# A change to a kernel

A Trainium2 kernel in raw Bass. Each change is traced through the code before it is run; then its result is given, and at the end why.

## The inputs

From the reference program:

~~~python
kernel_name = 'mk_decoder_preln_d1_seqx_r4_1d4873'
~~~

The reference program's inputs, by name, type and shape:

~~~text
x: float32 [8, 256, 256]
ctx_1024: float32 [8, 256, 256]
L0_attn_W_K: float32 [256, 256]
L0_attn_W_V: float32 [256, 256]
L0_attn_W1: float32 [64, 256]
L0_attn_W2: float32 [256, 64]
L0_attn_m1: float32 [64, 256]
L0_attn_m2: float32 [256, 64]
L0_xattn_Wq: float32 [256, 256]
L0_xattn_bq: float32 [256]
L0_xattn_Wk: float32 [256, 256]
L0_xattn_bk: float32 [256]
L0_xattn_Wv: float32 [256, 256]
L0_xattn_bv: float32 [256]
L0_ffn_Wqkv: float32 [6, 256, 3072]
L0_ffn_q_scale: float32 [6, 64]
L0_ffn_k_scale: float32 [6, 64]
L0_ffn_Wo: float32 [6, 1024, 256]
L0_ffn_ln_g: float32 [6, 256]
L0_ffn_ln_b: float32 [6, 256]
L0_ffn_W1: float32 [6, 256, 1364]
L0_ffn_b1: float32 [6, 1364]
L0_ffn_W2: float32 [6, 682, 256]
L0_ffn_b2: float32 [6, 256]
~~~

## The kernel

This version passes the check below. Parts that the changes do not touch are left out, as marked.

~~~python
import concourse.bass as bass
from concourse import mybir
from contextlib import ExitStack
FP32 = mybir.dt.float32
FP32R = mybir.dt.float32r
ALU = mybir.AluOpType
ACT = mybir.ActivationFunctionType
AXIS_X = mybir.AxisListType.X
P = 128
BATCH, TOKENS, DIM = 8, 256, 256
TILES = TOKENS // P
HALVES = DIM // P
MEMORY = 64
DEPTH, HEADS, HEAD_DIM, WINDOW = 6, 16, 64, 64
INNER = HEADS * HEAD_DIM
FFN = int(DIM * 4 * 2 / 3)
FFN_TILES = (FFN + P - 1) // P
FFN_REST = FFN - (FFN_TILES - 1) * P
QK_SCALE = 8.0
EPS = 1e-5
NORM_FLOOR = 1e-24
MASKED = 1e30
STEPS = DEPTH * BATCH
PAIRS = HEADS // 2
GROUPS = 2
GROUP_HEADS = HEADS // GROUPS
GROUP = GROUP_HEADS * HEAD_DIM
QUAD_HEADS = 4
W1_COLS = 2 * FFN
W1_PAD = FFN_TILES * P - FFN
BAND = TILES * P
FILLS = 22
DVE_READS = 2
ROTATIONS = 8
WIDE_FILLS = 7
WEIGHT_PIECES = (6, 6, 4, 3, 3, 3)
LAYER_PIECES = sum(WEIGHT_PIECES)
PIECES_UPTO = [sum(WEIGHT_PIECES[:blk]) for blk in range(len(WEIGHT_PIECES) + 1)]
WEIGHT_LOADS = (32, 64, 80, 112, 112, 144)
SCHEDULE = {
    0: [("unit", 1, 0)],
    1: [("rotate", 1, 0), ("unit", 1, 1), ("rotate", 1, 1), ("unit", 1, 2)],
    2: [("unit", 1, 3), ("rotate", 1, 2), ("turn", 1, 0)],
    3: [("rotate", 1, 3), ("project_out", 0), ("turn", 1, 1)],
    4: [("project_out", 1), ("turn", 1, 2), ("add_out",)],
    5: [("unit", 1, 4)],
    6: [("turn", 1, 3), ("unit", 1, 5), ("norm_stats",), ("input",)],
    7: [("unit", 0, 0), ("norm_apply",)],
    8: [("rotate", 0, 0), ("norm_turn",)],
    9: [("unit", 0, 1), ("gate", 0), ("rotate", 0, 1), ("unit", 0, 2), ("gate", 1), ("unit", 0, 3), ("gate", 2)],
    10: [("rotate", 0, 2), ("turn", 0, 0)],
    11: [("value", 0), ("rotate", 0, 3), ("turn", 0, 1), ("unit", 0, 4), ("low", 0)],
    12: [("value", 1), ("down", 0), ("turn", 0, 2), ("low", 1)],
    13: [("value", 2), ("down", 1), ("turn", 0, 3), ("low", 2)],
    14: [("down", 2)],
    15: [("unit", 0, 5), ("residual",)],
}
SPLITS = {
    "projections": {0: [(0, 0), (0, 1)], 3: [(0, 2), (0, 3)], 4: [(0, 4), (0, 5)],
                    8: [(1, 0)], 9: [(1, 1)], 11: [(1, 2)], 12: [(1, 3)], 13: [(1, 4)], 14: [(1, 5)]},
    "ffn": {7: [(2, 0), (2, 1)], 8: [(2, 2), (2, 3)], 11: [(3, 0), (3, 1)], 12: [(3, 2)], 13: [(4, 0), (4, 1)],
            14: [(4, 2), (5, 0)], 15: [(5, 1), (5, 2)]},
}
TABLES_TICK = 6
SHIFT_WIDE = 112
UNIT_AT, TRANSPOSE_AT = [{}, {}], [{}, {}]
for _tick in range(HEADS):
    for _item in SCHEDULE[_tick]:
        if _item[0] in ("unit", "turn"):
            _g, _u = _item[1:]
            (UNIT_AT if _item[0] == "unit" else TRANSPOSE_AT)[_g][_u] = len(UNIT_AT[_g]) + len(TRANSPOSE_AT[_g]) + 1
def wait(eng, semaphore, value):
    if not isinstance(value, int) or value > 0:
        eng.wait_ge(semaphore, value)
def wait_apart(eng, semaphore, value, passed):
    eng.wait_ge(semaphore, value)
    eng.sem_inc(passed, 1)
class Slot:
    def __init__(self, n, layer=0, attend=True, ffn=True, late=True, early=True,
                 late_layer=None, early_layer=None, switch=None, next_batch=None, ffn_batch=None):
        self.n, self.layer, self.attend, self.ffn, self.late, self.early = n, layer, attend, ffn, late, early
        self.late_layer = layer if late_layer is None else late_layer
        self.early_layer = layer if early_layer is None else early_layer
        self.switch = switch
        self.last = isinstance(layer, int) and layer == DEPTH - 1
        self.next_batch, self.ffn_batch = next_batch, ffn_batch
    def head(self, t, lag):
        if isinstance(self.n, int) and HEADS * self.n + t - lag < 0:
            return None
        if not self.attend and t >= lag:
            return None
        return HEADS * self.n + t - lag
    def dense(self, t):
        for item in SCHEDULE[t]:
            kind = item[0]
            if kind in ("unit", "rotate", "turn"):
                if (self.late if item[1] else self.early):
                    yield item
            elif kind == "input":
                if self.early:
                    yield item
            elif self.ffn:
                yield item
    def splits(self, t):
        return SPLITS.get(self.switch, {}).get(t, [])
def run_slots(eng, slot, before_layer=None):
    slot(Slot(-1, attend=False, ffn=False, late=False, next_batch=0))
    slot(Slot(0, ffn=False, next_batch=1))
    with eng.Fori(0, DEPTH - 1) as layer:
        if before_layer:
            before_layer(layer)
        with eng.Fori(1, BATCH - 1) as b:
            slot(Slot(layer * BATCH + b, layer, next_batch=b + 1, ffn_batch=b - 1))
        slot(Slot(layer * BATCH + (BATCH - 1), layer, early_layer=layer + 1, switch="projections",
                  next_batch=0, ffn_batch=BATCH - 2))
        slot(Slot(layer * BATCH + BATCH, layer, late_layer=layer + 1, early_layer=layer + 1,
                  switch="ffn", next_batch=1, ffn_batch=BATCH - 1))
    last = DEPTH - 1
    with eng.Fori(1, BATCH - 1) as b:
        slot(Slot(last * BATCH + b, last, next_batch=b + 1, ffn_batch=b - 1))
    slot(Slot(STEPS - 1, last, early=False, ffn_batch=BATCH - 2))
    slot(Slot(STEPS, last, attend=False, late=False, early=False, ffn_batch=BATCH - 1))
class Weights:
    STAGING = HALVES * 3 * GROUP
    def __init__(self, nc, ctx, D):
        def two(name, shape):
            return [ctx.enter_context(nc.sbuf_tensor(f"{name}{part}", shape, FP32R)) for part in range(2)]
        self.D = D
        self.qkv = two("w_qkv", [P, HALVES, 3, GROUPS, GROUP])
        self.out = two("w_out", [P, PAIRS, DIM])
        self.up_flat = two("w_up", [P, HALVES * W1_COLS + W1_PAD])
        self.up = [part[:, 0:HALVES * W1_COLS].rearrange("p (k n) -> p k n", k=HALVES) for part in self.up_flat]
        self.down = two("w_down", [P, FFN_TILES, DIM])
        self.staging = ctx.enter_context(nc.sbuf_tensor("staging", [P, self.STAGING], FP32))
        self.loaded, self.high, self.low = (ctx.enter_context(nc.semaphore(name)) for name in ("w_loaded", "w_high", "w_low"))
    def staged(self, blk):
        if blk < 2:
            return self.staging[:].rearrange("p (k c n) -> p k c n", k=HALVES, c=3)
        if blk == 2:
            return self.staging[:, 0:PAIRS * DIM].rearrange("p (k n) -> p k n", k=PAIRS)
        if blk == 5:
            return self.staging[:, 0:FFN_TILES * DIM].rearrange("p (k n) -> p k n", k=FFN_TILES)
        at = 0 if blk == 3 else self.STAGING - HALVES * FFN
        return self.staging[:, at:at + HALVES * FFN].rearrange("p (k n) -> p k n", k=HALVES)
    def split_views(self, blk):
        s = self.staged(blk)
        if blk < 2:
            return [[(s[:, k, c], self.qkv[0][:, k, c, blk, :], self.qkv[1][:, k, c, blk, :])] for k in range(HALVES) for c in range(3)]
        if blk == 2:
            return [[(s[:, k:k + 2], self.out[0][:, k:k + 2], self.out[1][:, k:k + 2])] for k in range(0, PAIRS, 2)]
        if blk < 5:
            pieces = []
            for a in range(0, FFN, 2 * P):
                b = min(a + 2 * P, FFN)
                at = FFN if blk == 3 else 0
                pieces.append([(s[:, :, a:b], self.up[0][:, :, at + a:at + b], self.up[1][:, :, at + a:at + b])])
            return pieces
        pieces = [[(s[:, k:k + 2], self.down[0][:, k:k + 2], self.down[1][:, k:k + 2])] for k in (0, 2)]
        return pieces + [[(s[0:rows, k], self.down[0][0:rows, k], self.down[1][0:rows, k])
                          for k, rows in ((FFN_TILES - 2, P), (FFN_TILES - 1, FFN_REST))]]
    def stage(self, sp, blk, layer):
        if blk != 4:
            wait(sp, self.low, layer * LAYER_PIECES + PIECES_UPTO[4 if blk == 5 else blk])
        dst = self.staged(blk)
        if blk < 2:
            src = self.D["w_qkv"][layer].rearrange("(k p) (c g n) -> k p c g n", p=P, c=3, g=GROUPS)
            for k in range(HALVES):
                sp.dma_start(dst[:, k], src[k, :, :, blk, :]).then_inc(self.loaded, 16)
        elif blk == 2:
            sp.dma_start(dst, self.D["w_out"][layer].rearrange("(k p) n -> p k n", p=P)).then_inc(self.loaded, 16)
        elif blk < 5:
            cols = slice(FFN, 2 * FFN) if blk == 3 else slice(0, FFN)
            sp.dma_start(dst, self.D["w_up"][layer][:, cols].rearrange("(k p) n -> p k n", p=P)).then_inc(self.loaded, 16)
        else:
            full = (FFN_TILES - 1) * P
            sp.dma_start(dst[:, 0:FFN_TILES - 1],
                         self.D["w_down"][layer][0:full, :].rearrange("(k p) n -> p k n", p=P)).then_inc(self.loaded, 16)
            sp.dma_start(dst[0:FFN_REST, FFN_TILES - 1], self.D["w_down"][layer][full:FFN, :]).then_inc(self.loaded, 16)
    def split_high(self, act, blk, piece, layer):
        act.wait_ge(self.loaded, layer * WEIGHT_LOADS[-1] + WEIGHT_LOADS[blk])
        for raw, high, _ in self.split_views(blk)[piece]:
            last = act.copy(high, raw)
        last.then_inc(self.high, 1)
    def split_low(self, dve, blk, piece, layer):
        dve.wait_ge(self.high, layer * LAYER_PIECES + PIECES_UPTO[blk] + piece + 1)
        for raw, high, low in self.split_views(blk)[piece]:
            last = dve.tensor_tensor(low, raw, high.bitcast(FP32), ALU.subtract)
        last.then_inc(self.low, 1)
def front(nc, T, D, W):
    with ExitStack() as ctx:
        def sb(name, shape, dt=FP32):
            return ctx.enter_context(nc.sbuf_tensor(name, shape, dt))
        def sem(name):
            return ctx.enter_context(nc.semaphore(name))
        QUAD = 4
        wk_mem = sb("wk_mem", [P, HALVES, DIM])
        w1t_mem = sb("w1t_mem", [P, HALVES, MEMORY])
        hidden_w = sb("hidden_w", [P, HALVES, MEMORY])
        w2t_mem = sb("w2t_mem", [MEMORY, DIM])
        wq = sb("wq_cross", [P, HALVES, DIM])
        wk = sb("wk_cross", [P, HALVES, DIM])
        wv = sb("wv_cross", [P, HALVES, DIM])
        bqk = sb("bqk", [P, 2 * HALVES])
        bv = sb("bv", [P, DIM])
        x = [sb(f"x{k}", [P, TILES, DIM]) for k in range(BATCH)]
        xn = [sb(f"xn{j}", [P, TILES, DIM]) for j in range(QUAD)]
        xnT = [sb(f"xnT{j}", [P, HALVES, TOKENS]) for j in range(QUAD)]
        ctxT = [sb(f"ctxT{j}", [P, HALVES, TOKENS]) for j in range(QUAD)]
        hidT = [sb(f"hidT{j}", [MEMORY, TOKENS]) for j in range(QUAD)]
        qT = [sb(f"fqT{j}", [P, HALVES, TOKENS]) for j in range(QUAD)]
        y = qT
# ... lines 212 to 222 left out
        bank = [[ctx.enter_context(nc.psum_tensor(f"fb{j}{i}", [P, 2, DIM], FP32)) for i in range(2)]
# ... lines 224 to 242 left out
        QUADS = BATCH // QUAD
        def as_tiles(seq):
            return seq.rearrange("(t p) d -> p t d", p=P)
        LN_ORDER = [(0, 0), (0, 1), (1, 0), (0, 2), (1, 1), (1, 2)]
        def ln_index(i, s, j):
            return LN_ORDER.index((i, s)) * QUAD + j
# ... lines 249 to 259 left out
            def load_context(k):
                sp.dma_start(ctxT[k % QUAD][:], D["ctxT"][k].rearrange("(k p) t -> p k t", p=P)).then_inc(ctx_in, 16)
# ... lines 262 to 284 left out
        def _(pe):
# ... lines 286 to 291 left out
            pe.wait_ge(folded, 1)
            def turn(i, s, j):
                pe.wait_ge(normed, ln_index(i, s, j) + 1)
                for h in range(HALVES):
                    for t in range(TILES):
                        last = pe.transpose(bank[j][0][:, h, t * P:(t + 1) * P], xn[j][:, t, h * P:(h + 1) * P], ident[:])
                last.then_inc(turned, 1)
            for i in range(QUADS):
                for j in range(QUAD):
                    turn(i, 0, j)
                for j in range(QUAD):
                    pe.wait_ge(turned_out, (i * 2 + 0) * QUAD + j + 1)
# ... lines 304 to 320 left out
                for j in range(QUAD):
                    turn(i, 1, j)
                for j in range(QUAD):
                    pe.wait_ge(k_out, i * QUAD + j + 1)
# ... lines 325 to 420 left out
                    for t in range(TILES):
                        last = dve.bn_stats(st[j][:, t, :], x[i * QUAD + j][:, t, :])
                    last.then_inc(stats, 1)
                    if j > 0:
                        aggregate(i, s, j - 1)
                aggregate(i, s, QUAD - 1)
                for j in range(QUAD):
                    dve.wait_ge(root, ln_index(i, s, j) + 1)
                    for t in range(TILES):
                        last = dve.tensor_scalar((y if s == 2 else xn)[j][:, t, :], x[i * QUAD + j][:, t, :], mv[j][:, t, 0:1], rstd[j][:, t:t + 1],
                                                 ALU.subtract, ALU.mult)
                    last.then_inc(normed, 1)
            def aggregate(i, s, j):
                wait_apart(dve, stats, ln_index(i, s, j) + 1, passed)
                for t in range(TILES):
                    last = dve.bn_aggr(mv[j][:, t, :], st[j][:, t, :])
                last.then_inc(moments, 1)
            for i in range(QUADS):
                if i == 0:
                    layer_norm(0, 0, lambda j: dve.wait_ge(x_in[0], QUAD * 16))
                for j in range(QUAD):
                    dve.wait_ge(read_ready, i * QUAD + j + 1)
                    dve.tensor_tensor(x[i * QUAD + j][:], bank[j][0][:], x[i * QUAD + j][:], ALU.add).then_inc(read_added, 1)
                layer_norm(i, 1, lambda j: dve.wait_ge(read_added, i * QUAD + j + 1))
                for j in range(QUAD):
                    dve.wait_ge(kv_ready, i * (2 * QUAD) + QUAD + j + 1)
                    dve.tensor_tensor(v[j][:], bank[j][1][:], bv[:].unsqueeze(1).broadcast_to([P, TILES, DIM]),
                                      ALU.add).then_inc(v_out, 1)
                for j in range(QUAD):
                    k = i * QUAD + j
                    dve.wait_ge(score_ready, k + 1)
                    dve.tensor_reduce(mx[j][:], bank[j][1][:], AXIS_X, ALU.max).then_inc(top, 1)
                    dve.wait_ge(top, k + 1)
                    dve.tensor_scalar(nb[j][:], mx[j][:], -(DIM ** -0.5), None, ALU.mult).then_inc(shift, 1)
                for j in range(QUAD):
                    dve.wait_ge(probs, i * QUAD + j + 1)
                    dve.reciprocal(rs[j][:], sm[j][:]).then_inc(inverse, 1)
                for j in range(QUAD):
                    k = i * QUAD + j
                    dve.wait_ge(cross_ready, k + 1)
                    dve.wait_ge(inverse, k + 1)
                    for t in range(TILES):
                        last = dve.scalar_tensor_tensor(x[k][:, t, :], bank[j][1][:, t, :], rs[j][:, t:t + 1],
                                                        x[k][:, t, :], ALU.mult, ALU.add)
                    last.then_inc(cross_added, 1)
                if i == 0:
                    layer_norm(1, 0, lambda j: dve.wait_ge(x_in[1], QUAD * 16))
                layer_norm(i, 2, lambda j: dve.wait_ge(cross_added, i * QUAD + j + 1))
def layers(nc, T, D, W):
    with ExitStack() as ctx:
        def sb(name, shape, dt=FP32):
            return ctx.enter_context(nc.sbuf_tensor(name, shape, dt))
        def sem(name):
            return ctx.enter_context(nc.semaphore(name))
        w_qkv, w_out, w_up, w_down = W.qkv, W.out, W.up_flat, W.down
        params = sb("params", [P, 2 * FFN_TILES + 2 * HALVES])
        b_down = sb("b_down", [P, DIM])
        qk_scales = sb("qk_scales", [P, 2, 2, HEAD_DIM // 2])
        tables = sb("tables", [P, 4, TILES, HEAD_DIM])
        y_in = sb("y_in", [P, TILES, DIM])
        xT = [sb(f"xT{s}", [P, HALVES, TOKENS + 2], FP32R) for s in range(2)]
        sums_sq = sb("sums_sq", [P, 4, GROUP_HEADS])
        inv_norm = sb("inv_norm", [P, 2, GROUP_HEADS])
        query_scale = sb("query_scale", [P, TILES, HEADS])
        with_cos = sb("with_cos", [P, 4, GROUP])
        with_sin = sb("with_sin", [P, 4, GROUP])
        qT = sb("qT", [P, PAIRS, TOKENS])
        kT = sb("kT", [P, PAIRS, TOKENS])
        v = sb("v", [P, TILES, INNER])
        v_mid = sb("v_mid", [P, INNER])
        shift = sb("shift", [P, QUAD_HEADS, TILES])
        sums = sb("sums", [P, 4, TILES])
        inv_sums = sb("inv_sums", [P, 4, TILES])
        probs = sb("probs", [P, 4, BAND])
        probsT = sb("probsT", [P, QUAD_HEADS, BAND])
        oT = [sb(f"oT{s}", [P, PAIRS, TOKENS], FP32R) for s in range(2)]
        res = sb("res", [P, TILES, DIM])
        ln_stats = sb("ln_stats", [P, TILES, HALVES, 6])
        ln_mv = sb("ln_mv", [P, TILES, 2])
        ln_rstd = sb("ln_rstd", [P, TILES])
        xn = sb("xn", [P, TILES, DIM])
        xnT = [sb(f"nT{s}", [P, HALVES, TOKENS], FP32R) for s in range(2)]
        gates = sb("gates", [P, FFN_TILES, TOKENS])
        hT = [sb(f"hT{s}", [P, 2, TOKENS], FP32R) for s in range(2)]
        project = [ctx.enter_context(nc.psum_tensor(f"project{i}", [P, GROUP], FP32)) for i in range(2)]
        score = [ctx.enter_context(nc.psum_tensor(f"score{i}", [P, GROUP], FP32)) for i in range(2)]
        turned = ctx.enter_context(nc.psum_tensor("turned", [P, GROUP], FP32))
        mix = ctx.enter_context(nc.psum_tensor("mix", [P, 2, TOKENS], FP32))
        wide = ctx.enter_context(nc.psum_tensor("wide", [P, 2, TOKENS], FP32))
        acc = ctx.enter_context(nc.psum_tensor("acc", [P, TILES, DIM], FP32))
        w_low = W.low
        params_loaded, scales_loaded, tables_built = sem("params_loaded"), sem("scales_loaded"), sem("tables_built")
        cleared, mid_loaded = sem("cleared"), sem("mid_loaded")
        y_loaded, res_loaded, y_stored = sem("y_loaded"), sem("res_loaded"), sem("y_stored")
        filled, act_read, dve_read = sem("filled"), sem("act_read"), sem("dve_read")
        squares_summed, floored, parts_ready = sem("squares_summed"), sem("floored"), sem("parts_ready")
        rotated, pool_step, tables_loaded, row_cleared = sem("rotated"), sem("pool_step"), sem("tables_loaded"), sem("row_cleared")
        scores_ready, scores_masked, exp_done = sem("scores_ready"), sem("scores_masked"), sem("exp_done")
        sums_inverted, probs_scaled = sem("sums_inverted"), sem("probs_scaled")
        probs_turned, probsT_copied, mixed = sem("probs_turned"), sem("probsT_copied"), sem("mixed")
        out_high, out_split = sem("out_high"), sem("out_split")
        attn_projected, acc_read, shifted = sem("attn_projected"), sem("acc_read"), sem("shifted")
        ln_stated, ln_moments, ln_root, ln_done = sem("ln_stated"), sem("ln_moments"), sem("ln_root"), sem("ln_done")
        ln_floor = sem("ln_floor")
        wide_filled, wide_read = sem("wide_filled"), sem("wide_read")
        xn_high, xn_low = sem("xn_high"), sem("xn_low")
        h_high, h_low, h_used, res_ready = sem("h_high"), sem("h_low"), sem("h_used"), sem("res_ready")
        x2_loaded, bias_added, x2_added = sem("x2_loaded"), sem("bias_added"), sem("x2_added")
        passed = sem("passed")
        block = ctx.enter_context(nc.Block())
        ident, mask, half = T["ident"], T["mask"], T["half"]
        def as_tiles(seq):
            return seq.rearrange("(t p) d -> p t d", p=P)
        def unit_fill(m, g, u):
            return m * FILLS + (2 + 10 * g + UNIT_AT[g][u])
        def turn_fill(m, g, u):
            return m * FILLS + (2 + 10 * g + TRANSPOSE_AT[g][u])
        def rotation(m, g, u):
            return m * ROTATIONS + (4 * g + u + 1)
        def last_use(blk, piece, layer):
            m = layer * BATCH
            return [(filled, m * FILLS - FILLS + (2 + UNIT_AT[0][5])), (filled, m * FILLS - FILLS + (12 + UNIT_AT[1][5])),
                    (attn_projected, m), (wide_filled, m * WIDE_FILLS - WIDE_FILLS + 2 + piece),
                    (wide_filled, m * WIDE_FILLS - WIDE_FILLS + 5 + piece), (h_used, m * 3 - 3 + piece + 1 + 1)][blk]
        @block.sync
        def _(sp):
            def load_tables(layer):
                wait(sp, parts_ready, layer * (BATCH * ROTATIONS))
                sp.dma_start(tables[:], D["rope"]).then_inc(tables_loaded, 16)
            def load_scales(layer):
                wait(sp, tables_built, layer)
                sp.dma_start(qk_scales[:], D["qk_scales"][layer].rearrange("(a b c) -> a b c", a=2, b=2).unsqueeze(0)
                             .broadcast_to([P, 2, 2, HEAD_DIM // 2])).then_inc(scales_loaded, 16)
            def load_mid(m, g):
                sp.wait_ge(act_read, unit_fill(m, g, 5))
                cols = slice(g * GROUP, (g + 1) * GROUP)
                sp.dma_start(v_mid[0:WINDOW, cols], v[WINDOW:P, 0, cols]).then_inc(mid_loaded, 16)
                sp.dma_start(v_mid[WINDOW:P, cols], v[0:WINDOW, 1, cols]).then_inc(mid_loaded, 16)
            def load_params(layer):
                wait(sp, acc_read, layer * (2 * BATCH) + 1)
                sp.dma_start(params[:], D["params"][layer]).then_inc(params_loaded, 16)
                sp.dma_start(b_down[:], D["b_down"][layer].unsqueeze(0).broadcast_to([P, DIM])).then_inc(params_loaded, 16)
            def slot(s):
                n = s.n
                f = n - 1
                if s.early:
                    wait(sp, filled, n * FILLS + 2)
                    sp.dma_start(y_in[:], as_tiles(D["y"][s.next_batch])).then_inc(y_loaded, 16)
                if isinstance(n, int) and n == -1:
                    load_tables(0)
                    load_scales(0)
                    load_params(0)
                if s.ffn:
                    wait(sp, y_stored, f * 16 + 1)
                    sp.dma_start(res[:], as_tiles(D["y"][s.ffn_batch])).then_inc(res_loaded, 16)
                if s.switch == "projections":
                    load_tables(s.layer + 1)
                if s.ffn:
                    wait(sp, acc_read, f * 2 + 1 + 1)
                    if s.last:
                        sp.wait_ge(res_ready, f)
                    else:
                        wait(sp, xn_low, f + 1)
                    sp.dma_start(xn[1:SHIFT_WIDE + 1, :, P:DIM], res[0:SHIFT_WIDE, :, P:DIM]).then_inc(shifted, 16)
                    sp.dma_start(xn[SHIFT_WIDE + 1:P, :, P:DIM], res[SHIFT_WIDE:P - 1, :, P:DIM]).then_inc(shifted, 16)
                    sp.dma_start(xn[0:1, 1, P:DIM], res[P - 1:P, 0, P:DIM]).then_inc(shifted, 16)
                if s.late:
                    load_mid(n, 1)
                if s.switch == "projections":
                    W.stage(sp, 1, s.layer + 1)
                    W.stage(sp, 2, s.layer + 1)
                if s.switch == "ffn":
                    W.stage(sp, 3, s.layer + 1)
                    W.stage(sp, 4, s.layer + 1)
                    W.stage(sp, 5, s.layer + 1)
                if s.ffn and s.last:
                    sp.wait_ge(xn_low, f + 1 + 1)
                    sp.dma_start(xn[:], as_tiles(D["x2"][s.ffn_batch])).then_inc(x2_loaded, 16)
                if s.early:
                    load_mid(n + 1, 0)
                if s.ffn:
                    wait(sp, acc_read, f * 2 + 2 + 1)
                    sp.dma_start(as_tiles(D["out" if s.last else "y"][s.ffn_batch]), res[:]).then_inc(y_stored, 16)
                if s.switch == "ffn":
                    load_params(s.layer + 1)
            def before_layer(layer):
                W.stage(sp, 0, layer + 1)
                load_scales(layer + 1)
            sp.sem_inc(y_stored, 1)
            run_slots(sp, slot, before_layer)
            sp.wait_ge(y_stored, STEPS * 16 + 1)
        @block.tensor
        def _(pe):
            PASSES = ((0, 0), (1, 0), (0, 1))
            def bank_free(x, m):
                y = x - 2
                step = m
                if y <= 0:
                    y, step = y + FILLS, m - 1
                if isinstance(step, int) and step < 0:
                    return
                wait(pe, act_read, step * FILLS + y)
                if y <= DVE_READS:
                    wait(pe, dve_read, step * DVE_READS + y)
            def dense(s, item):
                n, kind = s.n, item[0]
                f = n - 1
                if kind == "input":
                    m = n + 1
                    pe.wait_ge(y_loaded, m * 16 + 16)
                    for h in range(HALVES):
                        bank_free(h + 1, m)
                        for t in range(TILES):
                            last = pe.transpose(project[h][:, t * P:(t + 1) * P], y_in[:, t, h * P:(h + 1) * P], ident[:])
                        last.then_inc(filled, 1)
                elif kind == "unit":
                    g, u = item[1:]
                    m = n if g else n + 1
                    c, t = (u % 2, u // 2) if u < 4 else (2, u - 4)
                    if u == 0:
                        pe.wait_ge(w_low, (s.late_layer if g else s.early_layer) * LAYER_PIECES + PIECES_UPTO[g + 1])
                        if g == 0:
                            pe.wait_ge(act_read, m * FILLS + 2)
                            pe.wait_ge(dve_read, m * DVE_READS + 2)
                    x = 2 + 10 * g + UNIT_AT[g][u]
                    bank_free(x, m)
                    for h in range(HALVES):
                        for a, w in PASSES:
                            last = pe.matmul(project[(x - 1) % 2][:], xT[a][:, h, t * P:(t + 1) * P], w_qkv[w][:, h, c, g, :],
                                             start=(h == 0 and (a, w) == PASSES[0]), stop=(h == HALVES - 1 and (a, w) == PASSES[-1]))
                    last.then_inc(filled, 1)
                elif kind == "turn":
                    g, u = item[1:]
                    m = n if g else n + 1
                    x = 2 + 10 * g + TRANSPOSE_AT[g][u]
                    pe.wait_ge(rotated if u % 2 else parts_ready, rotation(m, g, u))
                    bank_free(x, m)
                    bank = project[(x - 1) % 2]
                    for p in range(4):
                        cols = slice(p * P, (p + 1) * P)
                        if u % 2:
                            last = pe.transpose(bank[:, cols], with_cos[:, u, cols], ident[:])
                        else:
                            pe.matmul(bank[:, cols], with_cos[:, u, cols], ident[:], start=True, stop=False, is_transpose=True)
                            last = pe.matmul(bank[:, cols], with_sin[:, u, cols], ident[:], start=False, stop=True, is_transpose=True)
                    last.then_inc(filled, 1)
                elif kind == "project_out":
                    t = item[1]
                    if t == 0:
                        pe.wait_ge(w_low, s.layer * LAYER_PIECES + PIECES_UPTO[3])
                        pe.wait_ge(out_split, f * PAIRS + PAIRS)
                        wait(pe, acc_read, f * 2 + 1)
                    for p in range(PAIRS):
                        for a, w in PASSES:
                            last = pe.matmul(acc[:, t, :], oT[a][:, p, t * P:(t + 1) * P], w_out[w][:, p, :],
                                             start=(p == 0 and (a, w) == PASSES[0]), stop=(p == PAIRS - 1 and (a, w) == PASSES[-1]))
                    if t == TILES - 1:
                        last.then_inc(attn_projected, 1)
                elif kind == "norm_turn":
                    pe.wait_ge(ln_done, f + 1)
                    wait(pe, wide_read, f * WIDE_FILLS + 1)
                    for h in range(HALVES):
                        for t in range(TILES):
                            last = pe.transpose(wide[:, h, t * P:(t + 1) * P], xn[:, t, h * P:(h + 1) * P], ident[:])
                    last.then_inc(wide_filled, 1)
                elif kind in ("gate", "value"):
                    i = item[1]
                    x = 2 + i if kind == "gate" else 5 + i
                    if x == 2:
                        pe.wait_ge(w_low, s.layer * LAYER_PIECES + PIECES_UPTO[5])
                        pe.wait_ge(xn_low, f + 1 + 1)
                    pe.wait_ge(wide_read, f * WIDE_FILLS + x - 1 + 1)
                    for k in range(2):
                        col = (2 * i + k) * P + (FFN if kind == "gate" else 0)
                        for h in range(HALVES):
                            for a, w in PASSES:
                                last = pe.matmul(wide[:, k, :], w_up[w][:, h * W1_COLS + col:h * W1_COLS + col + P], xnT[a][:, h, :],
                                                 start=(h == 0 and (a, w) == PASSES[0]), stop=(h == HALVES - 1 and (a, w) == PASSES[-1]))
                    last.then_inc(wide_filled, 1)
                elif kind == "down":
                    i = item[1]
                    if i == 0:
                        pe.wait_ge(w_low, s.layer * LAYER_PIECES + PIECES_UPTO[6])
                        pe.wait_ge(acc_read, f * 2 + 1 + 1)
                    pe.wait_ge(h_low, f * 3 + i + 1 + 1)
                    for k in range(2):
                        j = 2 * i + k
                        rows = P if j < FFN_TILES - 1 else FFN_REST
                        for t in range(TILES):
                            for a, w in PASSES:
                                last = pe.matmul(acc[:, t, :], hT[a][0:rows, k, t * P:(t + 1) * P], w_down[w][0:rows, j, :],
                                                 start=(j == 0 and t == 0 and (a, w) == PASSES[0]),
                                                 stop=(j == FFN_TILES - 1 and (a, w) == PASSES[-1]), skip_group_check=True)
                    last.then_inc(h_used, 1)
            sides = [slice(HEAD_DIM * side, HEAD_DIM * side + HEAD_DIM) for side in range(2)]
            def quad_scores(s, t, H):
                if t % GROUP_HEADS == 0:
                    pe.wait_ge(act_read, turn_fill(s.n, t // GROUP_HEADS, 3))
                wait(pe, scores_masked, H)
                pe.sem_inc(passed, 1)
                for k in range(QUAD_HEADS // 2):
                    pair = t // 2 + k
                    for w, first in enumerate((0, 0, WINDOW, P)):
                        for side, rows in enumerate(sides):
                            at = k * BAND + (w // 2) * P
                            last = pe.matmul(score[side][sides[w % 2], at:at + P], qT[rows, pair, w * WINDOW:(w + 1) * WINDOW],
                                             kT[rows, pair, first:first + P], start=True, stop=True)
                            if w == 3:
                                last.then_inc(scores_ready, 1)
            def turn_pair(k, H):
                pe.wait_ge(probs_scaled, H + 2)
                wait(pe, probsT_copied, H)
                for side in range(2):
                    pr = probs[:, k + side, :]
                    for i in range(TILES):
                        last = pe.transpose(turned[:, (TILES * side + i) * P:(TILES * side + i + 1) * P], pr[:, i * P:(i + 1) * P], ident[:])
                    last.then_inc(probs_turned, 1)
            def quad_mix(n, t, H, Q):
                if t % GROUP_HEADS == 0:
                    pe.wait_ge(act_read, unit_fill(n, t // GROUP_HEADS, 5))
                    pe.wait_ge(mid_loaded, n * 64 + 32 * (t // GROUP_HEADS) + 32)
                pe.wait_ge(probsT_copied, H + QUAD_HEADS)
# ... lines 743 to 769 left out
        def _(act):
            def dense(s, item):
                n, kind = s.n, item[0]
                f = n - 1
                if kind == "input":
                    m = n + 1
                    for h in range(HALVES):
                        act.wait_ge(filled, m * FILLS + h + 1)
                        act.copy(xT[0][:, h, h:h + TOKENS], project[h][:, 0:TOKENS]).then_inc(act_read, 1)
                elif kind == "unit":
                    g, u = item[1:]
                    m = n if g else n + 1
# ... lines 782 to 790 left out
                    else:
                        wait(act, mixed, m * HEADS - HEADS + GROUP_HEADS * (g + 1) if not (isinstance(m, int) and m == 0) else 0)
                        act.copy(v[:, u - 4, g * GROUP:(g + 1) * GROUP], bank[:]).then_inc(act_read, 1)
                elif kind == "turn":
                    g, u = item[1:]
                    m = n if g else n + 1
# ... lines 797 to 800 left out
                    act.copy(dst, bank[:].rearrange("p (a b) -> p a b", a=4)).then_inc(act_read, 1)
                elif kind == "norm_turn":
                    act.wait_ge(wide_filled, f * WIDE_FILLS + 1)
                    act.wait_ge(params_loaded, s.layer * 32 + 32)
# ... lines 805 to 810 left out
                    act.copy(xnT[0][:], xn[:]).then_inc(xn_high, 1)
                elif kind == "gate":
                    i = item[1]
                    act.wait_ge(wide_filled, f * WIDE_FILLS + 2 + i)
# ... lines 815 to 820 left out
                    last.then_inc(wide_read, 1)
                elif kind == "value":
                    i = item[1]
                    act.wait_ge(wide_read, f * WIDE_FILLS + 5 + i + 1)
# ... lines 825 to 830 left out
            def slot(s):
                if isinstance(s.n, int) and s.n == -1:
                    act.wait_ge(cleared, 2)
                for t in range(HEADS):
                    q = t % QUAD_HEADS
                    k = 2 * (q % 2)
                    H = s.head(t, q)
# ... lines 838 to 849 left out
                    H = s.head(t, 4)
# ... lines 851 to 863 left out
        def _(pool):
# ... lines 865 to 867 left out
            def dense(s, item):
                n, kind = s.n, item[0]
                f = n - 1
                if kind == "rotate":
                    g, u = item[1:]
                    m = n if g else n + 1
# ... lines 874 to 880 left out
                    else:
# ... lines 882 to 886 left out
                        pool.tensor_tensor(view, view, inv_norm[:, u // 2, :].unsqueeze(2).broadcast_to([P, GROUP_HEADS, HEAD_DIM]),
                                           ALU.mult).then_inc(rotated, 1)
                elif kind == "norm_stats":
                    wait_apart(pool, ln_moments, f + 1, passed)
                    pool.tensor_scalar(ln_mv[:, :, 1], ln_mv[:, :, 1], EPS, None, ALU.add).then_inc(ln_floor, 1)
                    pool.wait_ge(ln_floor, f + 1)
                    pool.tensor_tensor(ln_rstd[:], ln_mv[:, :, 1], half[:, 0:TILES], ALU.pow).then_inc(ln_root, 1)
                elif kind == "norm_turn":
                    wait_apart(pool, xn_low, f + 1 + 1, passed)
                    if not s.last:
# ... lines 897 to 910 left out
            def slot(s):
                for t in range(HEADS):
                    for item in s.dense(t):
                        dense(s, item)
            run_slots(pool, slot)
        @block.vector
        def _(dve):
            def build_tables(layer):
                dve.wait_ge(scales_loaded, layer * 16 + 16)
                dve.wait_ge(tables_loaded, layer * 16 + 16)
                for part in range(2):
                    scale = qk_scales[:, part].unsqueeze(1).broadcast_to([P, TILES, 2, HEAD_DIM // 2])
                    for k, sc in ((0, scale), (1, scale[:, :, ::-1, :])):
                        last = dve.tensor_tensor(tables[:, 2 * part + k].rearrange("p t (a b) -> p t a b", a=2),
                                                 tables[:, 2 * part + k].rearrange("p t (a b) -> p t a b", a=2), sc, ALU.mult)
                last.then_inc(tables_built, 1)
                dve.wait_ge(tables_built, layer + 1)
            def dense(s, item):
                n, kind = s.n, item[0]
                f = n - 1
                if kind == "input":
                    m = n + 1
                    for h in range(HALVES):
                        dve.wait_ge(act_read, m * FILLS + h + 1)
                        dve.tensor_tensor(xT[1][:, h, h:h + TOKENS], project[h][:, 0:TOKENS], xT[0][:, h, h:h + TOKENS].bitcast(FP32),
                                          ALU.subtract).then_inc(dve_read, 1)
                elif kind == "rotate":
                    g, u = item[1:]
                    m = n if g else n + 1
# ... lines 940 to 942 left out
                    def heads(ap):
                        return ap.rearrange("p (h a b) -> p h a b", h=GROUP_HEADS, a=2)
                    def table(k):
                        return tables[:, k, t, :].rearrange("p (a b) -> p a b", a=2).unsqueeze(1)\
                            .broadcast_to([P, GROUP_HEADS, 2, HEAD_DIM // 2])
# ... lines 948 to 954 left out
                    dve.tensor_tensor(heads(with_cos[:, u, :]), heads(with_cos[:, u, :]), table(2 * c), ALU.mult).then_inc(parts_ready, 1)
                elif kind == "add_out":
                    dve.wait_ge(attn_projected, f + 1)
                    dve.wait_ge(res_loaded, f * 16 + 16)
                    dve.tensor_tensor(res[:], acc[:], res[:], ALU.add).then_inc(acc_read, 1)
                elif kind == "norm_stats":
                    dve.wait_ge(shifted, f * 48 + 48)
                    dve.wait_ge(row_cleared, f + 1)
# ... lines 963 to 970 left out
                    last.then_inc(ln_moments, 1)
                elif kind == "norm_apply":
                    dve.wait_ge(ln_root, f + 1)
                    for t in range(TILES):
# ... lines 975 to 977 left out
                    last.then_inc(ln_done, 1)
                elif kind == "norm_turn":
                    dve.wait_ge(xn_high, f + 1)
                    dve.tensor_tensor(xnT[1][:], xn[:], xnT[0][:].bitcast(FP32), ALU.subtract).then_inc(xn_low, 1)
                elif kind == "value":
                    i = item[1]
                    dve.wait_ge(wide_filled, f * WIDE_FILLS + 5 + i)
# ... lines 985 to 992 left out
                    last.then_inc(wide_read, 1)
                elif kind == "low":
                    i = item[1]
                    dve.wait_ge(h_high, f * 3 + i + 1)
                    if i < 2:
                        dve.tensor_tensor(hT[1][:], gates[:, 2 * i:2 * i + 2, :], hT[0][:].bitcast(FP32), ALU.subtract).then_inc(h_low, 1)
                    else:
                        dve.tensor_tensor(hT[1][:, 0, :], gates[:, 4, :], hT[0][:, 0, :].bitcast(FP32), ALU.subtract)
                        dve.tensor_tensor(hT[1][0:FFN_REST, 1, :], gates[0:FFN_REST, 5, :], hT[0][0:FFN_REST, 1, :].bitcast(FP32),
                                          ALU.subtract).then_inc(h_low, 1)
                elif kind == "residual":
                    dve.wait_ge(h_used, f * 3 + 3 + 1)
                    dve.wait_ge(res_ready, f + 1)
                    dve.tensor_tensor(res[:], acc[:], res[:], ALU.add).then_inc(acc_read, 1)
            def slot(s):
                if isinstance(s.n, int) and s.n == -1:
                    build_tables(0)
                for t in range(HEADS):
                    q = t % QUAD_HEADS
                    H = s.head(t, q)
# ... lines 1013 to 1042 left out
                    for blk, piece in s.splits(t):
                        W.split_low(dve, blk, piece, s.layer + 1)
                    if s.switch == "projections" and t == TABLES_TICK:
                        build_tables(s.layer + 1)
            for semaphore in (acc_read, xn_low, wide_read, h_low):
                dve.sem_inc(semaphore, 1)
            run_slots(dve, slot)
def decoder_kernel(nc, D):
    with ExitStack() as ctx:
        T = {
            "ident": ctx.enter_context(nc.sbuf_tensor("ident", [P, P], FP32)),
            "mask": ctx.enter_context(nc.sbuf_tensor("mask", [P, BAND], FP32)),
            "half": ctx.enter_context(nc.sbuf_tensor("half", [P, GROUP_HEADS], FP32)),
        }
        W = Weights(nc, ctx, D)
        front(nc, T, D, W)
        layers(nc, T, D, W)
# ... lines 1060 to 1080 left out
def kernel(**inputs):
# ... lines 1082 to 1085 left out
    def columns(rows):
        tiles = (rows.shape[1] + P - 1) // P
        padded = np.zeros((rows.shape[0], tiles * P), rows.dtype)
        padded[:, :rows.shape[1]] = rows
        return padded.reshape(rows.shape[0], tiles, P).transpose(0, 2, 1)
# ... lines 1091 to 1114 left out
    D = {name: nc.dram_tensor(f"in_{name}", v.shape, mybir.dt.from_np(v.dtype), kind="ExternalInput").ap()
         for name, v in arrays.items()}
    D["out"] = nc.dram_tensor("out", (BATCH, TOKENS, DIM), FP32, kind="ExternalOutput").ap()
    for name in ("x2", "y"):
        D[name] = nc.dram_tensor(f"{name}_scratch", (BATCH, TOKENS, DIM), FP32, kind="Internal").ap()
# ... lines 1120 to 1123 left out
~~~

## The check

Each version is built for the chip and then run in the instruction-level simulator with its race detector on. The run must end, and the outputs must be finite and agree with the reference within bounds. A version can fail by a data race, a semaphore race, a deadlock, NaN or inf, wrong values, a read of memory that it has not written, or a refusal by the build. The simulator fills memory that was never written with NaN and refuses most reads of bytes that still belong to an earlier tile.

## Change 1, to the kernel above

~~~diff
--- before.py
+++ after.py
@@ -39,21 +39,21 @@
 WEIGHT_LOADS = (32, 64, 80, 112, 112, 144)
 SCHEDULE = {
     0: [("unit", 1, 0)],
-    1: [("rotate", 1, 0), ("unit", 1, 1), ("rotate", 1, 1), ("unit", 1, 2)],
-    2: [("unit", 1, 3), ("rotate", 1, 2), ("turn", 1, 0)],
-    3: [("rotate", 1, 3), ("project_out", 0), ("turn", 1, 1)],
-    4: [("project_out", 1), ("turn", 1, 2), ("add_out",)],
-    5: [("unit", 1, 4)],
-    6: [("turn", 1, 3), ("unit", 1, 5), ("norm_stats",), ("input",)],
-    7: [("unit", 0, 0), ("norm_apply",)],
-    8: [("rotate", 0, 0), ("norm_turn",)],
-    9: [("unit", 0, 1), ("gate", 0), ("rotate", 0, 1), ("unit", 0, 2), ("gate", 1), ("unit", 0, 3), ("gate", 2)],
-    10: [("rotate", 0, 2), ("turn", 0, 0)],
-    11: [("value", 0), ("rotate", 0, 3), ("turn", 0, 1), ("unit", 0, 4), ("low", 0)],
-    12: [("value", 1), ("down", 0), ("turn", 0, 2), ("low", 1)],
-    13: [("value", 2), ("down", 1), ("turn", 0, 3), ("low", 2)],
-    14: [("down", 2)],
-    15: [("unit", 0, 5), ("residual",)],
+    1: [("unit", 1, 1), ("rotate", 1, 0), ("project_out", 0)],
+    2: [("rotate", 1, 1), ("project_out", 1), ("unit", 1, 2)],
+    3: [("add_out",), ("rotate", 1, 2), ("unit", 1, 3), ("turn", 1, 0)],
+    4: [("norm_stats",), ("rotate", 1, 3), ("turn", 1, 1)],
+    5: [("unit", 1, 4), ("norm_apply",), ("unit", 1, 5), ("turn", 1, 2)],
+    6: [("norm_turn",), ("turn", 1, 3), ("input",), ("unit", 0, 0)],
+    7: [("gate", 0), ("unit", 0, 1), ("gate", 1), ("rotate", 0, 0), ("gate", 2)],
+    8: [("rotate", 0, 1), ("unit", 0, 2)],
+    9: [("value", 0), ("unit", 0, 3)],
+    10: [("rotate", 0, 2), ("value", 1), ("turn", 0, 0), ("low", 0)],
+    11: [("down", 0), ("value", 2), ("rotate", 0, 3), ("turn", 0, 1), ("low", 1)],
+    12: [("low", 2), ("turn", 0, 2)],
+    13: [("down", 1), ("unit", 0, 4)],
+    14: [("down", 2), ("turn", 0, 3), ("unit", 0, 5)],
+    15: [("residual",)],
 }
 SPLITS = {
     "projections": {0: [(0, 0), (0, 1)], 3: [(0, 2), (0, 3)], 4: [(0, 4), (0, 5)],
~~~

### Trace

1. The single hunk rewrites `SCHEDULE` ticks 1 to 15.
- The FFN chain moves earlier: project_out 3,4→1,2; add_out 4→3; norm_stats 6→4; norm_apply 7→5; norm_turn 8→6; gates 9→7; values 11,12,13→9,10,11; lows→10,11,12; downs 12,13,14→11,13,14.
- Group 1: (1,4) and (1,5) both sit at tick 5, before turn(1,2). Group 0: unit(0,0) 7→6, unit(0,1) 9→7, rotate(0,0) 8→7, unit(0,4) 11→13, unit(0,5) 15→14.
- `UNIT_AT` and `TRANSPOSE_AT` are recomputed. `SPLITS`, `TABLES_TICK = 6` and the SP order in `slot` are unchanged. Touched: `project`, `acc`, `wide`, `filled`, `act_read`, `w_low`, `out_split`, `mid_loaded`, `shifted`.

2. Fill numbers. Group 1 order: u0, u1, u2, u3, t0, t1, u4, u5, t2, t3, so UNIT_AT[1] = 1,2,3,4,7,8 and TRANSPOSE_AT[1] = 5,6,9,10. Group 0 order: u0, u1, u2, u3, t0, t1, t2, u4, t3, u5, so unit 4 = 8, unit 5 = 10. Input (tick 6) still lies after turn(1,3), fill 22, and before unit(0,0), fill 3. The sequence stays 1..22 with alternating banks, and `bank_free` waits on fill x−2. Rotations still run u = 0..3 in order per group, each after its unit and before its turn.

3. The bodies of ACT, DVE and PE `slot`, the ACT unit, the rotate and `quad_mix` are partly left out; the place of attention work against dense items within a tick cannot be read. On DVE the printed tail puts `split_low` after the left-out part and `build_tables` after the splits.

4. Does projection of group 1 meet its weights in time? `u == 0` waits `w_low >= late_layer*25 + PIECES_UPTO[2]` = +12 at tick 0. Pieces (1,0..5) are split at ticks 8 to 14 of the previous "projections" slot. Unchanged and closed.

5. Group 0 weights: unit(0,0) now runs at tick 6 and waits `w_low >= early_layer*25 + 6`. Block 0 splits at ticks 0, 3, 4 of the "projections" slot, all before 6. Their `last_use` is `filled >= m*22 − 22 + 2 + 10`; with m = 8 this is 166 = 7*22 + 12, unit(0,5) for step 7, issued at tick 14 of slot 6. That is met before slot 7.

6. Tables. rotate(0,0) in the "projections" slot must use the new layer's tables. `load_tables` waits `parts_ready >= layer*64`, which for layer 1 is rotation(7,1,3) = 56 + 8 = 64, at tick 4 (was 3). `build_tables` at the end of tick 6 waits `tables_loaded`, then `dve.wait_ge(tables_built, layer + 1)`. rotate(0,0) is at tick 7, after it on DVE. On SP, `load_tables` comes before the shift DMAs, which wait `acc_read` from add_out. DVE order: add_out (tick 3), rotate(1,2), then tick 4: **norm_stats, then rotate(1,3)**.

7. Is there a cycle at tick 4 of the "projections" slot (n = 7, f = 6)? The SP code runs in this order:
- `res` load;
- `if s.switch == "projections": load_tables(s.layer + 1)`, whose first line is `wait(sp, parts_ready, layer * (BATCH * ROTATIONS))` = 64;
- then `if s.ffn:` the three shift DMAs with `.then_inc(shifted, 16)`.

So `shifted` for f = 6 cannot rise from 288 to 336 until `parts_ready` reaches 64.

8. Counting `parts_ready`. The printed increment is the last DVE line of "rotate": `...table(2 * c), ALU.mult).then_inc(parts_ready, 1)`, one per rotate item at the branch's own indentation. For even u the PE waits `rotation(m, g, u)` = m*8 + 4g + u + 1 on it, which agrees with one increment per rotate. Slot −1 gives 1..4 (g = 0, m = 0). Slot 0 gives 5..8 (g = 1, m = 0), then 9..12. Slot 7 starts at 60 (rotation(7,0,3) = 56 + 4) and gives 61 at tick 1, 62 at tick 2, 63 at tick 3, and 64 with rotate(1,3).

9. DVE at tick 4 of slot 7 walks `s.dense(4)`, which yields `("norm_stats",)` first. Its first line is `dve.wait_ge(shifted, f * 48 + 48)` = 6*48 + 48 = 336. Counting check: FFN slots start at n = 1, f = 0, three DMAs of 16 each give 48 per slot, so after slot 6 (f = 5) the value is 288. The wait for 336 needs this slot's DMAs. DVE is stopped at this wait, and rotate(1,3) is the next item in its own stream, so `parts_ready` stays at 63.

10. The cycle: DVE waits `shifted >= 336`; SP has not issued the shift DMAs because it waits `parts_ready >= 64`; the 64th increment is a DVE instruction placed after the blocked wait. No other engine increments either semaphore in the printed lines. In the old schedule rotate(1,3) was at tick 3 and norm_stats at tick 6, so 64 arrived first. The hang is certain on every schedule that reaches slot 7. Slots 1 to 6 are without `switch == "projections"`, so SP skips `load_tables` there and they do not meet it.

11. Do slots −1 to 6 fail earlier? project_out(0) at tick 1 waits `out_split >= f*8 + 8`, all eight pairs of step f = n−1. Heads lag into the next slot through `head(t, lag)`; a lag of 4 is printed on ACT. If the last pair's mix or split is issued at tick 1 or later behind this wait on PE, slot 1 would already stop. Those lines are left out. Such a fault would also be a hang, and the wait itself protects `oT` from an early read.

12. `oT` overwrite: project_out reads earlier than before, which only widens the gap to the next writes of step n.

13. `v` write for unit(1,4), (1,5): `wait(act, mixed, m*16 − 16 + 16)` = all heads of step m−1, finished early in the slot; tick 5 as before for (1,4), one tick earlier for (1,5). For g = 0, `mixed >= m*16 − 8` with m = n+1 is head 8 of step n; the units are at ticks 13 and 14 (were 11 and 15), both later than the old 11. `load_mid(n, 1)` waits `act_read >= unit_fill(n,1,5)` = n*22 + 20, which covers both v tiles since (1,4) is fill 19. `quad_scores` waits `turn_fill(n,1,3)` = n*22 + 22, the last transpose, at tick 6 as before; for g = 0 it is fill 11, at tick 14 of the previous slot.

14. `qT`/`kT` overwrite: turn(1,0) moves later (2→3), turn(0,0) stays at tick 10, so no transpose lands earlier against the scores that read the old columns.

15. FFN chain: `hT` has one buffer. value(1) at tick 10 precedes low(0) in the list, and value(2) at tick 11 precedes low(1). The ACT "value" branch that writes `hT[0]` and raises `h_high` is left out after its first wait. If ACT's write for i = 1 waits on `h_used` or `h_low`, DVE's value(1) only needs `wide_filled`, then low(0) follows, and down(0) comes at tick 11. For value(2): DVE runs value(2), rotate(0,3), low(1); PE runs down(0) first. No cycle shows in printed lines. A race of ACT's `hT[0]` write against low(0) would need the omitted waits to lack `h_used`; this cannot be read.

16. SP order `load_mid(n,1)` follows the shift DMAs, which wait add_out at tick 3; its own wait is met at tick 5, ahead of the mix that needs `mid_loaded` after tick 8. Closed. No space or operand changes, so no build refusal arises.

17. Weighing. The cycle of steps 7 to 10 rests wholly on printed lines and is met at slot 7, the first layer switch, on every schedule. The possible earlier stop at project_out (step 11) is of the same kind. A race on `hT` (step 15) is only possible and depends on omitted lines. The forecast is a deadlock: DVE at `wait_ge(shifted, 336)` and SP at `wait(parts_ready, 64)`.

Verdict before the run: it deadlocks (chance of passing: 3 in 100).

### Result

The version deadlocked.

~~~text
DeadlockException: Deadlock detected!
simulate(): machine quiescent with 25 timeline(s) still parked — deadlock:
  core 0 I-1384: parked on SemWait { wait: SyncWait { sync_type: semaphore, id: 150, ant_name: Some("parts_ready"), wait_mode: sem_ge_reg, wait_value: None, wait_reg: Some("SP_tmp_1381") }, receive_overhead_ns: 0 }
  core 0 I-2963: parked on SemWait { wait: SyncWait { sync_type: semaphore, id: 146, ant_name: Some("act_read"), wait_mode: sem_ge_reg, wait_value: None, wait_reg: Some("PE_tmp_2960") }, receive_overhead_ns: 29 }
  core 0 I-5973: parked on SemWait { wait: SyncWait { sync_type: semaphore, id: 156, ant_name: Some("scores_masked"), wait_mode: sem_ge_reg, wait_value: None, wait_reg: Some("Activation_tmp_5970") }, receive_overhead_ns: 8 }
[cut]
~~~

## Trying a fix

Steps 7 to 10 found it: SP's parked `parts_ready` wait fits the 64 in `load_tables`, whose last increment DVE issues behind `norm_stats`. The message is cut before any `shifted` entry. Tick 4 must put `("rotate", 1, 3)` first; the SP order then stands.

~~~diff
--- before.py
+++ after.py
@@ -43,5 +43,5 @@
     2: [("rotate", 1, 1), ("project_out", 1), ("unit", 1, 2)],
     3: [("add_out",), ("rotate", 1, 2), ("unit", 1, 3), ("turn", 1, 0)],
-    4: [("norm_stats",), ("rotate", 1, 3), ("turn", 1, 1)],
+    4: [("rotate", 1, 3), ("norm_stats",), ("turn", 1, 1)],
     5: [("unit", 1, 4), ("norm_apply",), ("unit", 1, 5), ("turn", 1, 2)],
     6: [("norm_turn",), ("turn", 1, 3), ("input",), ("unit", 0, 0)],
~~~

`rotate` now raises `parts_ready` to 64 before DVE waits for `shifted`, so SP can load the tables and issue the shifts. Fill and rotation numbers stay, because units and turns keep their order, and no space is added. The main risk is `("rotate", 0, 0)` at tick 7 on Pool, close behind `build_tables` at tick 6: Pool's waits are left out. Later layer-switch and last-layer slots are also untested, but their printed waits show no cycle. Chance of passing: 82 in 100.

The patched version passed the check.

The run confirms that with `("rotate", 1, 3)` first at tick 4 the program ends and passes the race and value checks; the patched version was not run on a chip. The patch cures the fault. It gives up only the change's order of these two items, and in every slot, though only the "projections" slot needs it. Moving `load_tables` in SP's stream to just behind the shift DMAs would also break this cycle. The Pool risk in the forecast, a guess at left-out lines, did not show.

## Why change 1 failed

The rule comes from the code: a wait holds back what follows in that engine's stream, so an increment queued behind a wait cannot serve whatever that wait depends on. The original schedule was protected by rotate(1,3) at tick 3 and norm_stats at tick 6. A chip would hang too (not run): the Trainium skill, "Debugging Trainium Hangs", names unsatisfiable semaphore waits as a cause.

The trace in hindsight. Steps 7 to 10 decided it, and they hold. Steps 11 and 15 rested on left-out lines. The patched version keeps the new schedule except for the order of two items at tick 4, so the simulator met neither the early stop at project_out nor the `hT` race. The one increment per rotate in step 8 rested on partly left-out lines; the message and the passing run fit it.

To carry over. When a schedule table reorders items on one engine while another engine's issue order is fixed in code, list that fixed stream's waits in order, including those only in layer-switch slots. For each, check that the increment it needs is not queued behind a wait that depends, directly or through other engines, on something the fixed stream issues later.
